# A change to a kernel

A Trainium2 kernel in Tile for eight cores. Each change is traced through the code before it is run; then its result is given, and at the end why.

## The inputs

From the reference program:

~~~python
kernel_name = 'mk_macaron_d1_jaxref_r8_fb1567'
~~~

The reference program's inputs, by name, type and shape, before any split over the cores:

~~~text
L0_attn_x: bfloat16 [4, 512, 128]
L0_attn_norm_w: bfloat16 [2, 128]
L0_attn_in_proj_w: bfloat16 [2, 512, 128]
L0_attn_conv_w: bfloat16 [2, 256, 4]
L0_attn_conv_b: bfloat16 [2, 256]
L0_attn_x_proj_w: bfloat16 [2, 40, 256]
L0_attn_dt_w: bfloat16 [2, 256, 8]
L0_attn_dt_b: bfloat16 [2, 256]
L0_attn_A_log: bfloat16 [2, 256, 16]
L0_attn_Dp: bfloat16 [2, 256]
L0_attn_out_w: bfloat16 [2, 128, 256]
L0_ffn_Wr: bfloat16 [128, 8]
L0_ffn_br: bfloat16 [8]
L0_ffn_W1: bfloat16 [8, 128, 512]
L0_ffn_b1: bfloat16 [8, 512]
L0_ffn_W2: bfloat16 [8, 512, 128]
L0_ffn_b2: bfloat16 [8, 128]
~~~

## The kernel

This version passes the check below.

~~~python
import numpy as np
from concourse import mybir, bass
from concourse.libnrt import PhysicalAddress
from concourse.replica_groups import (
    get_cc_xor_peer_info,
    get_dma_mask_from_physical,
    logical_to_physical_core_id,
)
BF = mybir.dt.bfloat16
F32 = mybir.dt.float32
HF = mybir.dt.float16
AF = mybir.ActivationFunctionType
OP = mybir.AluOpType
POOL = mybir.EngineType.Pool
EPS = 1e-5
LAG = 3
CH = [(0, 256), (256, 256)]
NCH = len(CH)
SEQ = 512
NTM = SEQ // 128
def input_shard_spec():
    return {
        "L0_attn_x": (("core_a", "core_b"), None, None),
        "L0_ffn_W1": ("hbm", None, None),
        "L0_ffn_b1": ("hbm", None),
        "L0_ffn_W2": ("hbm", None, None),
        "L0_ffn_b2": ("hbm", None),
        "L0_attn_dt_w": (None, "hbm", None),
        "L0_attn_dt_b": (None, "hbm"),
        "L0_attn_A_log": (None, "hbm", None),
        "L0_attn_Dp": (None, "hbm"),
        "L0_attn_out_w": (None, None, "hbm"),
    }
def _const_tables():
    p = np.arange(128)
    ident = np.eye(128)
    cm = ident - 1.0 / 128
    onesd = np.full((128, 128), 1.0 / 128)
    t = np.arange(192)
    dd = t[None, :] - p[:, None]
    toep = np.where(dd >= 0, 0.6 ** np.maximum(dd, 0), 0.0)
    z = np.zeros((128, 248))
    z[p, 120 + p % 8] = 1.0
    halfi = 0.5 * ident
    row0 = np.zeros((128, 128))
    row0[0] = 1.0
    rsel = np.zeros((128, 384))
    for n in range(16):
        for e in range(8):
            rsel[8 + n, 128 + n * 8 + e] = 1.0
            rsel[24 + n, 256 + n * 8 + e] = 1.0
    parts = dict(ident=ident, cm=cm, onesd=onesd, row0=row0, toep=toep, z=z, halfi=halfi, rsel=rsel)
    off, cols = {}, 0
    for k, v in parts.items():
        off[k] = (cols, v.shape[1])
        cols += v.shape[1]
    import ml_dtypes
    table = np.concatenate(list(parts.values()), axis=1).astype(ml_dtypes.bfloat16)
    f = np.zeros((128, 2 * NTM * 8), np.float32)
    f[:, : NTM * 8] = np.tile(np.array([0.0] + [1.0] * 7), NTM)
    f[:, NTM * 8 :] = np.tile(1.0 / np.arange(1, 9), NTM)
    return table, off, f
def kernel(tc, ins, outs):
    nc = tc.nc
    A = {k.replace("L0_attn_", "").replace("L0_ffn_", ""): v for k, v in ins.items()}
    def ap(name):
        h = A[name]
        return h[tuple(slice(None) for _ in h.shape)]
    out = outs[0]
    table, off, ftab = _const_tables()
    ctab = nc.inline_tensor(table, name="ctab")
    ftb = nc.inline_tensor(ftab, name="ftab")
    with tc.sbuf_pool(name="w", bufs=1) as wp, tc.sbuf_pool(name="s", bufs=2) as sp, tc.psum_pool(name="ps", bufs=2) as pp:
        uid = [0]
        def W(shape, dtype=BF, name=None):
            uid[0] += 1
            return wp.tile(shape, dtype, name=name or f"w{uid[0]}")
        def S(shape, dtype=BF, tag=None, bufs=2):
            uid[0] += 1
            return sp.tile(shape, dtype, name=f"{tag}_{uid[0]}", tag=tag, bufs=bufs)
        def PS(shape, tag):
            uid[0] += 1
            return pp.tile(shape, F32, name=f"ps_{tag}_{uid[0]}", tag=tag, bufs={"m": 3, "y": 1}.get(tag, 2))
        def mm(o, l, r, start, stop=False):
            return nc.tensor.matmul(o, l, r, start=start, stop=stop, skip_group_check=True).ins
        V, SC, G = nc.vector, nc.scalar, nc.gpsimd
        SETS = {
            AF.Ln: "natural_log_exp_and_others",
            AF.Exp: "natural_log_exp_and_others",
            AF.Silu: "silu_and_others",
            AF.Softplus: "softplus",
        }
        order = mybir.DependencyInfo(mybir.DependencyClass.NoSync, mybir.DependencyReason.DATA)
        grp = dict(set=None, load=None, members=[])
        def act(**kw):
            name = SETS[kw["func"]]
            if name != grp["set"]:
                ld = SC.preload_act_table_set(name).ins
                for m in grp["members"] + ([grp["load"]] if grp["load"] is not None else []):
                    tc.add_manual_dep(ld, m.name, order, reason="table order")
                grp.update(set=name, load=ld, members=[])
            i = SC.activation(**kw).ins
            tc.add_manual_dep(i, grp["load"].name, order, reason="table order")
            grp["members"].append(i)
            return i
        act_warm = W([128, 1], F32, name="act_warm")
        V.memset(act_warm[:], 1.0)
        act(out=act_warm[:], in_=act_warm[:], func=AF.Exp)
        wz = W([128, 128], name="wz")
        V.memset(wz[:], 0.0)
        pw = PS([128, 512], "y")
        for i in range(40):
            mm(pw[:, 0:128], wz[:], wz[:], True, True)
        xtok = W([128, 4, 128], name="xtok")
        C = W([128, table.shape[1]], name="ctb")
        FT = W([128, 2, NTM * 8], F32, name="ftb")
        W1 = W([128, 4, 512], name="W1")
        W2 = W([128, 4, 4, 128], name="W2")
        b1r = W([16, 128], name="b1r")
        b1c = W([128, 16], F32, name="b1c")
        b2r = W([1, 512], name="b2r")
        Wr = W([128, 8], name="Wr")
        brb = W([128, 8], name="brb")
        inw = W([128, 2, 3, 128], name="inw")
        cw = W([128, 2, 2, 4], name="cw")
        cbp = W([128, 2, 2], name="cbp")
        cbf = W([128, 2, 2], F32, name="cbf")
        dtbp = W([128, 2], name="dtbp")
        dtbf = W([128, 2], F32, name="dtbf")
        xpw = W([40, 2, 2, 128], name="xpw")
        dtw = W([128, 2, 8], name="dtw")
        alog = W([128, 2, 16], name="alog")
        Dp = W([128, 2], name="Dp")
        ow = W([128, 2, 128], name="ow")
        nw = W([128, 2], name="nw")
        pid = nc.sync.partition_id()
        hh = pid & 1
        own = hh * 128
        oth = 128 - own
        NE = off["toep"][0]
        x_ap = ap("x").rearrange("a (c p) d -> p (a c) d", p=128)
        nc.sync.dma_start(out=xtok[:], in_=x_ap)
        nc.scalar.dma_start(out=C[:, 0:NE], in_=ctab[:, 0:NE])
        nc.sync.dma_start(out=W1[:], in_=ap("W1").rearrange("e d f -> d e f"))
        nc.scalar.dma_start(out=b1r[:], in_=ap("b1").rearrange("e (c p) -> (e c) p", p=128))
        nc.gpsimd.dma_start(out=FT[:], in_=ftb[:, :])
        nc.sync.dma_start(out=Wr[:, 0:4], in_=ap("Wr")[:, bass.ds(hh * 4, 4)])
        nc.sync.dma_start(out=Wr[:, 4:8], in_=ap("Wr")[:, bass.ds(4 - hh * 4, 4)])
        nc.sync.dma_start(out=brb[:, 0:4], in_=ap("br")[bass.ds(hh * 4, 4)].partition_broadcast(128))
        nc.sync.dma_start(out=brb[:, 4:8], in_=ap("br")[bass.ds(4 - hh * 4, 4)].partition_broadcast(128))
        for i, o in enumerate([own, oth]):
            nc.sync.dma_start(out=cw[:, :, i, :], in_=ap("conv_w")[:, bass.ds(o, 128), :].rearrange("l e k -> e l k"))
        nc.sync.dma_start(out=b2r[:], in_=ap("b2").flatten().unsqueeze(0))
        nc.sync.dma_start(out=W2[:], in_=ap("W2").rearrange("e (c p) d -> p e c d", c=4))
        nc.sync.dma_start(out=C[:, NE:], in_=ctab[:, NE:])
        for i, o in enumerate([own, oth, own + 256]):
            nc.sync.dma_start(out=inw[:, :, i, :], in_=ap("in_proj_w")[:, bass.ds(o, 128), :].rearrange("l e d -> e l d"))
        for i, o in enumerate([own, oth]):
            nc.sync.dma_start(out=xpw[:, :, i, :], in_=ap("x_proj_w")[:, :, bass.ds(o, 128)].rearrange("l r e -> r l e"))
            nc.sync.dma_start(out=cbp[:, :, i], in_=ap("conv_b")[:, bass.ds(o, 128)].rearrange("l e -> e l"))
        nc.gpsimd.dma_start(out=alog[:], in_=ap("A_log").rearrange("l e n -> e l n"))
        nc.gpsimd.dma_start(out=nw[:], in_=ap("norm_w").rearrange("l d -> d l"))
        nc.gpsimd.dma_start(out=dtw[:], in_=ap("dt_w").rearrange("l e r -> e l r"))
        nc.gpsimd.dma_start(out=ow[:], in_=ap("out_w").rearrange("l d e -> d l e"))
        nc.gpsimd.dma_start(out=dtbp[:], in_=ap("dt_b").rearrange("l e -> e l"))
        nc.gpsimd.dma_start(out=Dp[:], in_=ap("Dp").rearrange("l e -> e l"))
        def K(name, a=None, b=None):
            o, n = off[name]
            return C[:, o + (a or 0) : o + (n if b is None else b)]
        I = K("ident")
        cst = W([128, 2], F32, name="cst")
        EPSC, EPS2C = (cst[:, i : i + 1] for i in range(2))
        V.memset(EPSC, EPS)
        V.memset(EPS2C, EPS * EPS)
        T = SEQ
        xT = W([128, T], name="xT")
        p1 = W([128, T], name="p1")
        pr1 = W([128, T], name="pr1")
        x1b = W([128, T], name="x1b")
        x0 = W([128, T], name="x0")
        xab = W([128, T], name="xab")
        xnp = [W([128, T + 3], HF, name=f"xnp{l}") for l in range(2)]
        po = [W([128, T], name=f"lpo{l}") for l in range(2)]
        pr = [W([128, T], name=f"lpr{l}") for l in range(2)]
        om = [W([128, w // 128, 128], name=f"om{c}") for c, (_, w) in enumerate(CH)]
        fin = [W([128, 8, w // 128, 128], name=f"fin{c}") for c, (_, w) in enumerate(CH)]
        for l in range(2):
            G.memset(xnp[l][:, 0:3], 0.0)
        dAb = [W([128, 16, w], F32, name=f"dA{c}") for c, (_, w) in enumerate(CH)]
        for c in range(NCH):
            V.memset(fin[c][:], 0.0)
        for d_ in dAb:
            G.memset(d_[:, :, 0:1], 0.0)
        Wk = W([128, 2, 2, 4, 128], HF, name="Wk")
        Wz = W([128, 2, 128], HF, name="Wz")
        xph = W([128, 2, 2, 384], HF, name="xph")
        owT = W([128, 2, 128], name="owT")
        Asel = W([128, 2, 16, 16, 8], name="Asel")
        dD = W([128, 2, 128], HF, name="dD")
        R = [W([40, 384], name=f"R{l}") for l in range(2)]
        ea = W([128, 2, 16], F32, name="ea")
        nea = W([128, 2, 16], name="nea")
        nwf = W([128, 2], F32, name="nwf")
        Dpf = W([128, 2], F32, name="Dpf")
        def prep_x():
            ps = PS([128, 512], "m")
            for i in range(4):
                mm(ps[:, i * 128 : (i + 1) * 128], xtok[:, i, :], I, True, True)
            V.tensor_copy(xT[:, 0:256], ps[:, 0:256])
            SC.copy(xT[:, 256:512], ps[:, 256:512])
        def prep_b1():
            ps = PS([128, 512], "m")
            mm(ps[:, 0:16], b1r[:], I[0:16, 0:16], True, True)
            V.tensor_copy(b1c[:], ps[:, 0:16])
        dgs = {}
        sqs = [None]
        last_ms = [None]
        first_r = []
        def prep_small():
            G.tensor_scalar(ea[:], alog[:], 85.0, None, OP.min)
            i_ = act(out=ea[:], in_=ea[:], func=AF.Exp)
            tc.add_manual_dep(i_, first_r[0].name, order, reason="normalization first")
            G.tensor_scalar(nea[:], ea[:], -1.0, None, OP.mult)
            G.tensor_copy(nwf[:], nw[:])
            G.tensor_copy(Dpf[:], Dp[:])
            G.tensor_copy(dtbf[:], dtbp[:])
            G.tensor_copy(cbf[:], cbp[:])
            for l in range(2):
                for hf in range(2):
                    dg = dgs[l, hf] = W([128, 4, 128], name=f"diag{l}{hf}")
                    G.tensor_tensor(
                        out=dg[:],
                        in0=I.unsqueeze(1).broadcast_to([128, 4, 128]),
                        in1=cw[:, l, hf, :].unsqueeze(2).broadcast_to([128, 4, 128]),
                        op=OP.mult,
                    )
            for l in range(2):
                G.memset(R[l][:, 0:128], 0.0)
                G.tensor_copy(R[l][:, 128:384], K("rsel")[0:40, 128:384])
                G.tensor_scalar(dD[:, l], I, Dpf[:, l : l + 1], None, OP.mult)
            for l in range(2):
                G.tensor_tensor(
                    out=Asel[:, l],
                    in0=I.rearrange("p (c e) -> p c e", e=8).unsqueeze(2).broadcast_to([128, 16, 16, 8]),
                    in1=nea[:, l].unsqueeze(1).unsqueeze(3).broadcast_to([128, 16, 16, 8]),
                    op=OP.mult,
                )
        def warm(n, ap_):
            pw_ = PS([128, 512], "y")
            for _ in range(n):
                i_ = mm(pw_[:], wz[:], ap_, True, True)
                tc.add_manual_dep(i_, last_ms[0].name, order, reason="statistics first")
        def prep_mamba(l):
            for hf in range(2):
                ps = PS([128, 512], "v" if hf else "A")
                mm(ps[:], inw[:, l, hf, :], dgs[l, hf][:].rearrange("p k e -> p (k e)"), True, True)
                wk = Wk[:, l, hf].rearrange("p k e -> p (k e)")
                if hf:
                    SC.activation(out=wk, in_=ps[:], func=AF.Copy, scale=nwf[:, l : l + 1])
                else:
                    V.tensor_scalar(wk, ps[:], nwf[:, l : l + 1], None, OP.mult)
            ps = PS([128, 512], "A")
            mm(ps[:, 0:128], inw[:, l, 2, :], I, True)
            mm(ps[:, 128:256], ow[:, l, :], I, False)
            mm(ps[0:8, 256:384], dtw[:, l, :], I, False, True)
            V.tensor_scalar(Wz[:, l, :], ps[:, 0:128], nwf[:, l : l + 1], None, OP.mult)
            V.tensor_copy(owT[:, l, :], ps[:, 128:256])
            V.tensor_copy(R[l][0:8, 0:128], ps[0:8, 256:384])
        def prep_xp(l, after=None):
            for hf in range(2):
                ps = PS([128, 512], "v" if hf else "A")
                mm(ps[:, 0:384], xpw[:, l, hf, :], R[l][:], True, True)
                i_ = V.tensor_copy(xph[:, l, hf, :], ps[:, 0:384]).ins
                if after is not None:
                    tc.add_manual_dep(i_, after.name, order, reason="chain first")
        def mean_sq(psx, TC, j=""):
            sq = S([128, TC], BF, "sq" + j, bufs=1 if j else 2)
            sqs[0] = sq
            SC.activation(out=sq[:], in_=psx, func=AF.Square)
            ms = PS([128, 512], "m")
            last_ms[0] = mm(ms[:, 0:TC], K("onesd"), sq[:], True, True)
            return ms
        def rsq(ms, scale, bias, tag, TC):
            lg = S([128, TC], F32, "lg" + ("J" if TC > 256 else ""), bufs=1 if TC > 256 else 2)
            r = S([128, TC], F32, tag, bufs=1 if TC > 256 else 2)
            act(out=lg[:], in_=ms[:, 0:TC], func=AF.Ln, scale=scale, bias=bias)
            act(out=r[:], in_=lg[:], func=AF.Exp, scale=-0.5)
            return r
        sems_i = [0]
        def swap(cc, dst, src):
            sem = cc.sems[sems_i[0]]
            sems_i[0] += 1
            for arm in tc.SwitchCoreId(engines=[POOL], n=128):
                info = get_cc_xor_peer_info(arm.logical, 1)
                cc.remote_dma(dst, src, remote_sem=sem, pid=info.peer_pid, routing_id=info.peer_routing_id, dma_engine_mask=info.peer_dma_mask)
            cc.wait_inc(sem, 16, acquire=[dst], expected_ns=1500)
        def entmax(xn, NT, nm):
            lgp = PS([128, 512], "m")
            for i in range(NT):
                mm(lgp[:, i * 8 : (i + 1) * 8], xn[:, i * 128 : (i + 1) * 128], Wr[:], i == 0, i == NT - 1)
            sh = [128, NT, 8]
            def E(tag, n=8):
                return S([128, NT, n], F32, "en_" + tag + nm, bufs=1 if nm else 2)
            def b8(a):
                return a.broadcast_to(sh)
            L, z, q, S1, q2, S2 = (E(t) for t in ("L", "z", "q", "S1", "q2", "S2"))
            V.tensor_tensor(out=L[:], in0=lgp[:, 0 : NT * 8].rearrange("p (n e) -> p n e", e=8), in1=brb[:].unsqueeze(1).broadcast_to(sh), op=OP.add)
            for i in range(NT):
                V.max(z[:, i, :], L[:, i, :])
            V.tensor_tensor(out=q[:], in0=z[:], in1=b8(z[:, :, 0:1]), op=OP.subtract)
            def fl(t):
                return t[:].rearrange("p n e -> p (n e)")
            a, u, r, tau, qL, p2 = (E(t) for t in ("a", "u", "r", "tau", "qL", "p2"))
            V.tensor_tensor_scan(fl(S1), FT[:, 0, 0 : NT * 8], fl(q), 0.0, OP.mult, OP.add)
            V.tensor_tensor(out=fl(q2), in0=fl(q), in1=fl(q), op=OP.mult)
            V.tensor_tensor(out=fl(a), in0=fl(S1), in1=FT[:, 1, 0 : NT * 8], op=OP.mult)
            V.tensor_tensor_scan(fl(S2), FT[:, 0, 0 : NT * 8], fl(q2), 0.0, OP.mult, OP.add)
            V.tensor_tensor(out=fl(u), in0=fl(a), in1=fl(S1), op=OP.mult)
            V.tensor_tensor(out=fl(u), in0=fl(u), in1=fl(S2), op=OP.subtract)
            V.scalar_tensor_tensor(out=fl(u), in0=fl(u), scalar=4.0, in1=FT[:, 1, 0 : NT * 8], op0=OP.add, op1=OP.mult)
            V.tensor_scalar(fl(u), fl(u), 4e-18, None, OP.max)
            act(out=fl(r), in_=fl(u), func=AF.Ln, scale=0.25)
            act(out=fl(r), in_=fl(r), func=AF.Exp, scale=0.5)
            V.tensor_tensor(out=qL[:], in0=L[:], in1=b8(z[:, :, 0:1]), op=OP.subtract)
            V.scalar_tensor_tensor(out=fl(tau), in0=fl(a), scalar=0.5, in1=fl(r), op0=OP.mult, op1=OP.subtract)
            V.scalar_tensor_tensor(out=fl(tau), in0=fl(q), scalar=0.5, in1=fl(tau), op0=OP.mult, op1=OP.min)
            tm, sm = (E(t, 1) for t in ("tm", "sm"))
            V.reduce_max(tm[:], tau[:], axis=mybir.AxisListType.X)
            V.scalar_tensor_tensor(out=qL[:], in0=qL[:], scalar=0.5, in1=b8(tm[:]), op0=OP.mult, op1=OP.subtract)
            for i in range(NT):
                V.scalar_tensor_tensor(out=p2[:, i], in0=qL[:, i], scalar=0.0, in1=qL[:, i], op0=OP.max, op1=OP.mult, accum_out=sm[:, i])
            V.reciprocal(sm[:], sm[:])
            g = S([128, NT, 8], F32, "en_g" + nm)
            V.scalar_tensor_tensor(out=g[:], in0=p2[:], scalar=0.5, in1=b8(sm[:]), op0=OP.mult, op1=OP.mult)
            V.scalar_tensor_tensor(out=fl(g), in0=fl(g), scalar=0.5e-9, in1=fl(g), op0=OP.is_gt, op1=OP.mult)
            return g
        def ffn_ln(srcs, t0, TC, nm):
            xn = S([128, TC], BF, "xnf" + nm)
            for o in range(0, TC, 256):
                w = min(256, TC - o)
                px = PS([128, 512], "m")
                for i, s in enumerate(srcs):
                    mm(px[:, 0:w], K("cm"), s[:, t0 + o : t0 + o + w], i == 0, i == len(srcs) - 1)
                ms = mean_sq(px[:, 0:w], w)
                r = rsq(ms, 1.0, EPSC, "r", w)
                V.tensor_tensor(out=xn[:, o : o + w], in0=px[:, 0:w], in1=r[:], op=OP.mult)
            return xn, entmax(xn, TC // 128, nm)
        def ffn_ln_tok():
            bs = S([128, NTM, 6], F32, "bst", bufs=1)
            mv = S([128, NTM, 2], F32, "bmv", bufs=1)
            rs = S([128, NTM], F32, "brs", bufs=1)
            xc = S([128, NTM, 128], BF, "bxc", bufs=1)
            xn = S([128, SEQ], BF, "xnf1", bufs=1)
            for i in range(NTM):
                V.bn_stats(bs[:, i, :], xtok[:, i, :])
            for i in range(NTM):
                V.bn_aggr(mv[:, i, :], bs[:, i, :])
            act(out=rs[:], in_=mv[:, :, 1], func=AF.Ln, bias=EPSC)
            first_r.append(act(out=rs[:], in_=rs[:], func=AF.Exp, scale=-0.5))
            ps = PS([128, 512], "m")
            for i in range(NTM):
                V.tensor_scalar(xc[:, i, :], xtok[:, i, :], mv[:, i, 0:1], rs[:, i : i + 1], OP.subtract, OP.mult)
                mm(ps[:, i * 128 : (i + 1) * 128], xc[:, i, :], I, i == 0, i == NTM - 1)
            V.tensor_copy(xn[:, 0:256], ps[:, 0:256])
            SC.copy(xn[:, 256:512], ps[:, 256:512])
            return xn, entmax(xn, NTM, "1")
        def ffn(srcs, c):
            t0, TC = CH[c]
            ffn_down(srcs, c, *ffn_up(srcs, t0, TC))
        def ffn_up(srcs, t0, TC, lnd=None):
            GC = 512 // TC
            xn, g = lnd or ffn_ln(srcs, t0, TC, "")
            EN = 4 * 256 // TC
            hs = [S([128, EN, 4, TC], BF, "hffn") for _ in range(4 // EN)]
            for e in range(4):
                for fp in range(4 // GC):
                    ps = PS([128, 512], "m" if lnd and fp % 2 else "A")
                    for k in range(GC):
                        f = fp * GC + k
                        mm(ps[:, k * TC : (k + 1) * TC], W1[:, e, f * 128 : (f + 1) * 128], xn[:], k == 0, k == GC - 1)
                    for k in range(GC):
                        f = fp * GC + k
                        dst, src, bias = hs[e // EN][:, e % EN, f, :], ps[:, k * TC : (k + 1) * TC], b1c[:, e * 4 + f : e * 4 + f + 1]
                        if (lnd or t0) and f == 3:
                            V.tensor_scalar(dst, src, bias, 0.0, OP.add, OP.max)
                        else:
                            SC.activation(out=dst, in_=src, func=AF.Relu, bias=bias)
            return g, hs, t0
        def ffn_down(srcs, c, g, hs, h0):
            t0, TC = CH[c]
            NT = TC // 128
            for i in range(NT):
                j = (t0 - h0) // 128 + i
                ps = PS([128, 4, 128], "v")
                mm(ps[:].rearrange("p e d -> p (e d)"), K("row0")[0:1, :], b2r[:], True)
                for e in range(4):
                    for f in range(4):
                        mm(ps[:, e, :], hs[0][:, e, f, j * 128 : (j + 1) * 128], W2[:, e, f, :], False, e == 3 and f == 3)
                og = S([128, 4, 128], BF, "og", bufs=4)
                V.tensor_tensor(out=og[:], in0=ps[:], in1=g[:, j, 0:4].unsqueeze(2).broadcast_to([128, 4, 128]), op=OP.mult)
                pps = PS([128, 512], "y" if i == 0 else "v")
                for e in range(4):
                    mm(pps[:, 0:128], I, og[:, e, :], e == 0)
                for k, s in enumerate(srcs):
                    mm(pps[:, 0:128], s[:, t0 + i * 128 : t0 + (i + 1) * 128], K("halfi"), False, k == len(srcs) - 1)
                SC.copy(om[c][:, i, :], pps[:, 0:128])
        def ffn1_down(g, hs, h0):
            pps = PS([128, 512], "y")
            for i in range(NTM):
                ps = PS([128, 4, 128], "v" if i < 2 else "A")
                mm(ps[:].rearrange("p e d -> p (e d)"), K("row0")[0:1, :], b2r[:], True)
                for e in range(4):
                    for f in range(4):
                        mm(ps[:, e, :], hs[e // 2][:, e % 2, f, i * 128 : (i + 1) * 128], W2[:, e, f, :], False, e == 3 and f == 3)
                og = S([128, 4, 128], BF, "og", bufs=4)
                V.tensor_tensor(out=og[:], in0=ps[:], in1=g[:, i, 0:4].unsqueeze(2).broadcast_to([128, 4, 128]), op=OP.mult)
                for e in range(4):
                    mm(pps[:, i * 128 : (i + 1) * 128], og[:, e, :], I, e == 0 and i == 0, e == 3 and i == NTM - 1)
            with tc.high_priority():
                SC.copy(p1[:, 0:256], pps[:, 0:256])
                V.tensor_copy(p1[:, 256:512], pps[:, 256:512])
        hprev = {}
        last_v = [None]
        uBprev = {}
        st = {}
        def pre_0():
            px = PS([128, 512], "m")
            for i, s in enumerate([xT, p1, pr1]):
                mm(px[:], K("cm"), s[:], i == 0, i == 2)
            ms = mean_sq(px[:], SEQ, "J")
            with tc.high_priority():
                warm(2, sqs[0][:])
                rn = rsq(ms, 1.0 + EPS, EPS2C, "rnJ", SEQ)
                for t0, TC in CH:
                    xi = V.tensor_tensor(out=xnp[0][:, 3 + t0 : 3 + t0 + TC], in0=px[:, t0 : t0 + TC], in1=rn[:, t0 : t0 + TC], op=OP.mult).ins
            prep_xp(1, xi)
            msb = S([128, SEQ], F32, "msJ", bufs=1)
            pxb = S([128, SEQ], F32, "pxJ", bufs=1)
            V.tensor_copy(pxb[:], px[:])
            V.tensor_copy(msb[:], ms[:])
            keep.extend([pxb, msb])
            pcs = [conv(0, c) for c in range(NCH)]
            xs = [silu(0, c, *pcs[c]) for c in range(NCH)]
            ds = [proj(0, c, xs[c]) for c in range(NCH)]
            return xs, ds
        keep = []
        def keep_x1():
            pxb, msb = keep
            r0 = rsq(msb, 1.0, EPSC, "rJ", SEQ)
            for t0, TC in CH:
                tt = slice(t0, t0 + TC)
                V.tensor_tensor(out=x0[:, tt], in0=pxb[:, tt], in1=r0[:, tt], op=OP.mult)
            p2 = PS([128, 512], "A")
            for i, s in enumerate([xT, p1, pr1]):
                mm(p2[:], I, s[:], i == 0, i == 2)
            SC.copy(x1b[:], p2[:])
        def pre_1(c):
            t0, TC = CH[c]
            tt = slice(t0, t0 + TC)
            px = PS([128, 512], "m")
            for i, s in enumerate([x0, po[0], pr[0]]):
                mm(px[:, 0:TC], I, s[:, tt], i == 0, i == 2)
            ms = mean_sq(px[:, 0:TC], TC)
            rn = rsq(ms, 1.0, EPSC, "rn", TC)
            V.tensor_tensor(out=xnp[1][:, 3 + t0 : 3 + t0 + TC], in0=px[:, 0:TC], in1=rn[:], op=OP.mult)
            SC.copy(xab[:, tt], px[:, 0:TC])
            xbz = silu(1, c, *conv(1, c))
            post(1, c, xbz, *proj(1, c, xbz))
        def conv(l, c):
            t0, TC = CH[c]
            xn = xnp[l]
            pc = PS([128, 2, TC], "m")
            for hf in range(2):
                for k in range(4):
                    mm(pc[:, hf, :], Wk[:, l, hf, k, :], xn[:, t0 + k : t0 + k + TC], hf == 0 and k == 0, hf == 1 and k == 3)
            pz = PS([128, 512], "m" if l else "v")
            mm(pz[:, 0:TC], Wz[:, l, :], xn[:, t0 + 3 : t0 + 3 + TC], True, True)
            return pc, pz
        def silu(l, c, pc, pz):
            t0, TC = CH[c]
            xbz = S([128, 3, TC], HF, "xbz")
            for hf in range(2):
                act(out=xbz[:, hf], in_=pc[:, hf], func=AF.Silu, bias=cbf[:, l, hf : hf + 1])
            act(out=xbz[:, 2], in_=pz[:, 0:TC], func=AF.Silu)
            return xbz
        def proj(l, c, xbz):
            t0, TC = CH[c]
            pd = PS([128, 2, TC], "m")
            for hf in range(2):
                mm(pd[:, 0, :], xph[:, l, hf, 0:128], xbz[:, hf, :], hf == 0)
            for hf in range(2):
                mm(pd[:, 1, :], xph[:, l, hf, 256:384], xbz[:, hf, :], False, hf == 1)
            dl = S([128, TC], BF, "dl")
            act(out=dl[:], in_=pd[:, 0, :], func=AF.Softplus, bias=dtbf[:, l : l + 1])
            return pd, dl
        def post(l, c, xbz, pd, dl, after=None):
            t0, TC = CH[c]
            NT = TC // 128
            Cr = S([128, TC], BF, "Cr")
            SC.copy(Cr[:], pd[:, 1, :])
            BT = S([128, NT, 128], BF, "BT")
            pb = PS([128, NT, 128], "m")
            for i in range(NT):
                ts = slice(i * 128, (i + 1) * 128)
                mm(pb[:, i, :], xbz[:, 0, ts], xph[:, l, 0, 128:256], i == 0)
                mm(pb[:, i, :], xbz[:, 1, ts], xph[:, l, 1, 128:256], False, i == NT - 1)
            SC.copy(BT[:], pb[:])
            u = S([128, TC], BF, "u")
            i_ = V.tensor_tensor(out=u[:], in0=dl[:], in1=xbz[:, 0], op=OP.mult).ins
            if after is not None:
                tc.add_manual_dep(i_, after.name, order, reason="chain first")
            pu = PS([128, NT, 128], "m")
            for i in range(NT):
                mm(pu[:, i, :], u[:, i * 128 : (i + 1) * 128], I, i == 0, i == NT - 1)
            uT = S([128, NT, 128], BF, "uT")
            V.tensor_copy(uT[:], pu[:])
            st[l, c] = (xbz, Cr, dl, uT, BT)
        last_uB = [None]
        def pre_b(l, c):
            t0, TC = CH[c]
            NT, GC = TC // 128, 512 // TC
            xbz, Cr, dl, uT, BT = st[l, c]
            uB = S([128, NT, 16, 16, 8], BF, "uB", bufs=3)
            for hf in range(2):
                for i in range(NT):
                    eng = G if hf == 1 and i == NT - 1 and (l, c) != (0, 1) else V
                    i_ = eng.tensor_tensor(
                        out=uB[:, i, hf * 8 : hf * 8 + 8],
                        in0=uT[:, i, hf * 64 : hf * 64 + 64].rearrange("p (c e) -> p c e", e=8).unsqueeze(2).broadcast_to([128, 8, 16, 8]),
                        in1=BT[:, i, :].rearrange("p (n e) -> p n e", e=8).unsqueeze(1).broadcast_to([128, 8, 16, 8]),
                        op=OP.mult,
                    ).ins
                    if eng is V:
                        last_uB[0] = i_
            hx = None
            if c > 0:
                ph = PS([128, 512], "m")
                for k in range(16):
                    mm(ph[:, k : k + 1], Asel[:, l, k].rearrange("p n e -> p (n e)"), dl[:, 0:1], k == 0, k == 15)
                hx = S([128, 16], F32, "hx")
                act(out=hx[:], in_=ph[:, 0:16], func=AF.Exp)
            dA = dAb[c]
            for cp in range(16 // GC):
                pa = PS([128, GC, TC], "A")
                for k in range(GC):
                    mm(pa[:, k, :], Asel[:, l, cp * GC + k].rearrange("p n e -> p (n e)"), dl[:], k == 0, k == GC - 1)
                act(out=dA[:, cp * GC : (cp + 1) * GC, 1:TC], in_=pa[:, :, 1:TC], func=AF.Exp)
            st[l, c] = (xbz, Cr, uB, dA, hx)
        def scan(l, c):
            t0, TC = CH[c]
            NT, GC = TC // 128, 512 // TC
            tt = slice(t0, t0 + TC)
            xbz, Cr, uB, dA, hx = st[l, c]
            hi = None
            if c > 0:
                hi = S([128, 16], BF, "hi")
                V.tensor_tensor(out=hi[:].unsqueeze(2), in0=hx[:].unsqueeze(2), in1=hprev[l], op=OP.mult)
            h = S([128, 16, TC], BF, "h")
            py = PS([128, 512], "y")
            mm(py[:, 0:TC], dD[:, l, :], xbz[:, 0, :], True)
            pend = []
            def ymm(cp, hC):
                for k in range(GC):
                    cc_ = cp * GC + k
                    i_ = mm(py[:, 0:TC], K("z", 120 - 8 * cc_, 248 - 8 * cc_), hC[:, k, :], False, cc_ == 15)
                    tc.add_manual_dep(i_, last_v[0].name, order, reason="values first")
            for cp in range(16 // GC):
                pv = PS([128, GC, TC], "v")
                cs = slice(cp * GC, (cp + 1) * GC)
                if c > 0:
                    for k in range(GC):
                        mm(pv[:, k, 0:64], uBprev[l][:, cp * GC + k].rearrange("p n e -> p (n e)"), K("toep", 128, 192), k == 0)
                    mm(pv[:, :, 0:1], I, hi[:, cs].unsqueeze(2), False)
                for k in range(GC):
                    for i in range(NT):
                        n = min(192, TC - i * 128)
                        last_v[0] = mm(pv[:, k, i * 128 : i * 128 + n], uB[:, i, cp * GC + k].rearrange("p n e -> p (n e)"), K("toep", 0, n), c == 0 and k == 0 and i == 0, k == GC - 1 and i == NT - 1)
                V.tensor_tensor_scan(
                    h[:, cs].rearrange("p a t -> p (a t)"), dA[:, cs].rearrange("p a t -> p (a t)"), pv[:].rearrange("p a t -> p (a t)"), 0.0, OP.mult, OP.add
                )
                hC = S([128, GC, TC], BF, "hC", bufs=6)
                (V if cp == 16 // GC - 1 else G).tensor_tensor(out=hC[:], in0=h[:, cs], in1=Cr[:].unsqueeze(1).broadcast_to([128, GC, TC]), op=OP.mult)
                pend.append((cp, hC))
                if cp >= LAG:
                    ymm(*pend.pop(0))
            for p_ in pend:
                ymm(*p_)
            hprev[l] = h[:, :, TC - 1 : TC]
            uBprev[l] = uB[:, NT - 1]
            yg = S([128, TC], BF, "yg")
            with tc.high_priority():
                V.tensor_tensor(out=yg[:], in0=py[:, 0:TC], in1=xbz[:, 2], op=OP.mult)
                mm(py[:, TC : 2 * TC], owT[:, l, :], yg[:], True, True)
                V.tensor_copy(po[l][:, tt], py[:, TC : 2 * TC])
        G8 = [list(range(8))]
        shared = [pr1[:], pr[0][:], pr[1][:]] + [f[:] for f in fin]
        with tc.collective(replica_groups=G8, shared_outs=shared, sems=4 * NCH) as cc:
            def sw(dst, src, c):
                swap(cc, dst[:, CH[c][0] : CH[c][0] + CH[c][1]], src[:, CH[c][0] : CH[c][0] + CH[c][1]])
            lnd = ffn_ln_tok()
            prep_b1()
            prep_small()
            up = ffn_up([xT], 0, SEQ, lnd)
            prep_x()
            ffn1_down(*up)
            swap(cc, pr1[:], p1[:])
            prep_mamba(0)
            prep_xp(0)
            prep_mamba(1)
            xs, ds = pre_0()
            post(0, 0, xs[0], *ds[0])
            pre_b(0, 0)
            post(0, 1, xs[1], *ds[1], after=last_uB[0])
            keep_x1()
            scan(0, 0)
            sw(pr[0], po[0], 0)
            pre_b(0, 1)
            pre_1(0)
            pre_b(1, 0)
            scan(0, 1)
            sw(pr[0], po[0], 1)
            pre_1(1)
            pre_b(1, 1)
            scan(1, 0)
            sw(pr[1], po[1], 0)
            F2 = [x1b, xab, po[1], pr[1]]
            up0 = ffn_up(F2, *CH[0])
            scan(1, 1)
            sw(pr[1], po[1], 1)
            outf = W([128, 4, SEQ // 128, 128], name="outf")
            fsem = cc.sems[sems_i[0] : sems_i[0] + NCH]
            def gather(c):
                for arm in tc.SwitchCoreId(engines=[POOL], n=128):
                    me = arm.logical
                    d = logical_to_physical_core_id(me - me % 8)
                    s = logical_to_physical_core_id(me)
                    pa_ = PhysicalAddress.from_phys(d)
                    cc.remote_dma(fin[c][:, me % 8], om[c][:], remote_sem=fsem[c], pid=pa_.pnc, routing_id=pa_.rid, dma_engine_mask=get_dma_mask_from_physical(s, d))
            def store(c):
                t0, TC = CH[c]
                NT = TC // 128
                for arm in tc.SwitchCoreId(engines=[POOL], n=128):
                    me = arm.logical
                    if me % 8 == 0:
                        n = 0
                        for r in range(8):
                            n += bin(get_dma_mask_from_physical(logical_to_physical_core_id(me + r), logical_to_physical_core_id(me))).count("1")
                        cc.wait_inc(fsem[c], n, acquire=[fin[c][:]])
                fv = fin[c][:].rearrange("p (b h) i d -> p b h i d", h=2)
                V.tensor_tensor(out=outf[:, :, t0 // 128 : t0 // 128 + NT, :], in0=fv[:, :, 0], in1=fv[:, :, 1], op=OP.add)
                for i in range(NT):
                    eng = nc.sync if i == 0 else nc.scalar
                    o = t0 + i * 128
                    eng.dma_start(out=out[:, o : o + 128, :].rearrange("b p d -> p b d"), in_=outf[:, :, o // 128, :])
            ffn_down(F2, 0, *up0)
            gather(0)
            ffn(F2, 1)
            gather(1)
            for c in range(NCH):
                store(c)
~~~

## The check

Each version is built for the chip and then run in the instruction-level simulator with its race detector on. The run must end, and the outputs must be finite and agree with the reference within bounds. A version can fail by a data race, a semaphore race, a deadlock, NaN or inf, wrong values, a read of memory that it has not written, or a refusal by the build. The simulator fills memory that was never written with NaN and refuses most reads of bytes that still belong to an earlier tile. Tile gives a tile its slot at its first write; tiles of one tag take their slots in the order in which the code first writes them, while other ready work may be reordered; a deadlock over slots is found when the kernel is built. The race detector takes semaphore waits and drains, with what follows from them, as order. Queue order serves between TensorE's matmuls and transposes, except in the row-tile case below; on another engine it does not order a compute instruction's write after an earlier compute instruction's read, whatever the distance. It also counts as data races, when nothing orders them, two engines on one PSUM bank and 32-partition quadrant, reads included; two matmuls from different row tiles of one tiling mode into one bank and quadrant; and two Pool instructions in which different Q7 cores both read or both write the same 16 partitions, the cores being counted from each operand's start partition. A wait on an engine's compute instruction covers its earlier compute instructions. Most reads of SBUF or PSUM bytes last written under another tensor's name are refused, padding included.

## Change 1, to the kernel above

~~~diff
--- before.py
+++ after.py
@@ -294,10 +294,14 @@
                 info = get_cc_xor_peer_info(arm.logical, 1)
                 cc.remote_dma(dst, src, remote_sem=sem, pid=info.peer_pid, routing_id=info.peer_routing_id, dma_engine_mask=info.peer_dma_mask)
             cc.wait_inc(sem, 16, acquire=[dst], expected_ns=1500)
+        def toks(i, NT, base, nm=""):
+            if nm:
+                return slice(base + i * 128, base + (i + 1) * 128)
+            return slice(base + i, base + NT * 128, NT)
         def entmax(xn, NT, nm):
             lgp = PS([128, 512], "m")
             for i in range(NT):
-                mm(lgp[:, i * 8 : (i + 1) * 8], xn[:, i * 128 : (i + 1) * 128], Wr[:], i == 0, i == NT - 1)
+                mm(lgp[:, i * 8 : (i + 1) * 8], xn[:, toks(i, NT, 0, nm)], Wr[:], i == 0, i == NT - 1)
             sh = [128, NT, 8]
             def E(tag, n=8):
                 return S([128, NT, n], F32, "en_" + tag + nm, bufs=1 if nm else 2)
@@ -374,14 +378,16 @@
             hs = [S([128, EN, 4, TC], BF, "hffn") for _ in range(4 // EN)]
             for e in range(4):
                 for fp in range(4 // GC):
-                    ps = PS([128, 512], "m" if lnd and fp % 2 else "A")
+                    ps = PS([128, 512], "m" if (lnd or t0) and fp % 2 else "A")
                     for k in range(GC):
                         f = fp * GC + k
                         mm(ps[:, k * TC : (k + 1) * TC], W1[:, e, f * 128 : (f + 1) * 128], xn[:], k == 0, k == GC - 1)
                     for k in range(GC):
                         f = fp * GC + k
                         dst, src, bias = hs[e // EN][:, e % EN, f, :], ps[:, k * TC : (k + 1) * TC], b1c[:, e * 4 + f : e * 4 + f + 1]
-                        if (lnd or t0) and f == 3:
+                        if t0 and f == 3:
+                            G.tensor_scalar(dst, src, bias, 0.0, OP.add, OP.max)
+                        elif lnd and f == 3:
                             V.tensor_scalar(dst, src, bias, 0.0, OP.add, OP.max)
                         else:
                             SC.activation(out=dst, in_=src, func=AF.Relu, bias=bias)
@@ -390,19 +396,18 @@
             t0, TC = CH[c]
             NT = TC // 128
             for i in range(NT):
-                j = (t0 - h0) // 128 + i
                 ps = PS([128, 4, 128], "v")
                 mm(ps[:].rearrange("p e d -> p (e d)"), K("row0")[0:1, :], b2r[:], True)
                 for e in range(4):
                     for f in range(4):
-                        mm(ps[:, e, :], hs[0][:, e, f, j * 128 : (j + 1) * 128], W2[:, e, f, :], False, e == 3 and f == 3)
+                        mm(ps[:, e, :], hs[0][:, e, f, toks(i, NT, t0 - h0)], W2[:, e, f, :], False, e == 3 and f == 3)
                 og = S([128, 4, 128], BF, "og", bufs=4)
-                V.tensor_tensor(out=og[:], in0=ps[:], in1=g[:, j, 0:4].unsqueeze(2).broadcast_to([128, 4, 128]), op=OP.mult)
+                V.tensor_tensor(out=og[:], in0=ps[:], in1=g[:, i, 0:4].unsqueeze(2).broadcast_to([128, 4, 128]), op=OP.mult)
                 pps = PS([128, 512], "y" if i == 0 else "v")
                 for e in range(4):
                     mm(pps[:, 0:128], I, og[:, e, :], e == 0)
                 for k, s in enumerate(srcs):
-                    mm(pps[:, 0:128], s[:, t0 + i * 128 : t0 + (i + 1) * 128], K("halfi"), False, k == len(srcs) - 1)
+                    mm(pps[:, 0:128], s[:, toks(i, NT, t0)], K("halfi"), False, k == len(srcs) - 1)
                 SC.copy(om[c][:, i, :], pps[:, 0:128])
         def ffn1_down(g, hs, h0):
             pps = PS([128, 512], "y")
@@ -648,10 +653,12 @@
                         cc.wait_inc(fsem[c], n, acquire=[fin[c][:]])
                 fv = fin[c][:].rearrange("p (b h) i d -> p b h i d", h=2)
                 V.tensor_tensor(out=outf[:, :, t0 // 128 : t0 // 128 + NT, :], in0=fv[:, :, 0], in1=fv[:, :, 1], op=OP.add)
-                for i in range(NT):
-                    eng = nc.sync if i == 0 else nc.scalar
-                    o = t0 + i * 128
-                    eng.dma_start(out=out[:, o : o + 128, :].rearrange("b p d -> p b d"), in_=outf[:, :, o // 128, :])
+                for b in range(0, 4, 2):
+                    eng = nc.sync if b == 0 else nc.scalar
+                    eng.dma_start(
+                        out=out[b : b + 2, t0 : t0 + TC, :].rearrange("b (p i) d -> p b (i d)", i=NT),
+                        in_=outf[:, b : b + 2, t0 // 128 : t0 // 128 + NT, :].rearrange("p b i d -> p b (i d)"),
+                    )
             ffn_down(F2, 0, *up0)
             gather(0)
             ffn(F2, 1)
~~~

### Trace

1. The diff, hunk by hunk.
 - Hunk 1 adds `toks(i, NT, base, nm)`: a contiguous 128-wide slice when `nm` is non-empty, else a slice of step NT. `entmax` uses it for the stationary operand of the router matmul.
 - Hunk 2, in `ffn_up`: the tag of `ps` becomes "m" on odd `fp` when `lnd or t0`, and the f == 3 Relu for `t0` nonzero moves from `V.tensor_scalar` to `G.tensor_scalar`. `dst` is `hs` in SBUF; `src` is `ps`.
 - Hunk 3, in `ffn_down`: drops `j`, reads `hs` and the residual sources through `toks`, and reads `g[:, i, 0:4]`.
 - Hunk 4, in `store`: two DMAs, each over two batches and all the chunk's tokens, replace one DMA per 128-token block.

2. Hunk 1, first trips. `ffn_ln_tok` calls `entmax(xn, NTM, "1")`, so `nm` is "1" and `toks(0, 4, 0, "1")` is 0:128, as before. `ffn_ln` from `ffn_up` passes `nm=""`, NT = 2: i = 0 gives slice(0, 256, 2), i = 1 gives slice(1, 256, 2). Each has 128 elements, since 1, 3, ..., 255 are 128 values. The stationary operand `xn[:, 1:256:2]` has step 2 in bf16, and starts at an element-aligned address. Is a step in the stationary operand legal? The Trainium skill's TensorE page allows a weight column step from -1,023 to 1,024 for fast weight load, "packed or strided". It closes.

3. Router rows. `lgp[:, 0:8]` now holds on partition p the logits of token 2p, and `lgp[:, 8:16]` those of token 2p+1. Hence `g[p, i]` belongs to token 2p+i. The rest of `entmax` works per partition and per n, so nothing else depends on the order. That change needs its consumers to agree; step 6 tests them.

4. Hunk 2, the engine. Who reaches the new branch? The call `ffn_up([xT], 0, SEQ, lnd)` has t0 = 0, so it takes `elif lnd and f == 3`, as before. `ffn_up(F2, *CH[0])` has t0 = 0 and `lnd` None: all SC, and tags all "A". `ffn(F2, 1)` does `t0, TC = CH[c]`, which is (256, 256), then `ffn_up(srcs, 256, 256)`: GC = 512 // 256 = 2, EN = 4, one `hs` tile. For e = 0, fp = 0: f = 0, 1, both on SC. For fp = 1: f = 2 on SC, and f = 3 enters `if t0 and f == 3:` and executes `G.tensor_scalar(dst, src, bias, 0.0, OP.add, OP.max)`. The same occurs for e = 1, 2, 3: four instructions.
 What is `src`? `ps[:, k * TC : (k + 1) * TC]` with k = 1, that is `ps[:, 256:512]`, and `ps = PS([128, 512], "m" ...)`. `PS` returns `pp.tile(shape, F32, ...)`, and `pp` is `tc.psum_pool(name="ps", bufs=2)`. So the input of a Pool instruction is in PSUM.

5. Does anything redirect it? `V, SC, G = nc.vector, nc.scalar, nc.gpsimd` binds G to the Pool engine explicitly; it is not `nc.any`, where the engine is picked. The other G calls of the kernel show SBUF operands only, among them `ea`, `alog`, `nea`, `dg`, `cw`, `R`, `Asel`, `uB` from `uT` and `BT` (both copied out of PSUM first), and `hC` from `h` and `Cr`. The Trainium skill's PSUM page states that GpSimd cannot touch PSUM at all and that a GpSimd op with a PSUM operand fails the back end's BIR verifier. The call is under a Python `if` with constants, so it is emitted on every build. This is a refusal by the build, independent of schedule.

6. Hunk 2, tags, and hunk 3. The "m" tag has 3 buffers, "A" 2. Odd `fp` with t0 = 256 is fp = 1, taking one "m" slot each for four tiles. At that point `lgp`, `px` and `ms` of `ffn_ln` have readers already written in code, so their slots can be released; no cycle shows.
 In `ffn_down`, c = 0: `up0` gives h0 = 0, t0 - h0 = 0; c = 1: h0 = 256, t0 - h0 = 0. `toks(1, 2, 0)` is slice(1, 256, 2), within `hs`'s TC = 256. `j` was (t0 - h0) // 128 + i = i in both cases, so `g[:, i, 0:4]` is the same element. The output partition p of `ps` is token 2p+i, matching `g` from step 3. The residual `s[:, toks(i, NT, t0)]` for c = 1, i = 1 is slice(257, 512, 2), 128 elements ending at 511, and names token 256+2p+1. All three agree, so `om[c][p, i]` is token t0+2p+i.

7. Hunk 4. Does the destination match? `out[b : b+2, t0 : t0+256, :]` rearranged "b (p i) d -> p b (i d)" with i = 2 gives row t0 + 2p + i, which is step 6's token. (i d) merges: i stride 128 elements, d stride 1. The source `outf[:, b:b+2, t0//128 : t0//128+2, :]`, with `outf` [128, 4, 4, 128], merges i and d as contiguous 256, b stride 512. Shapes are [128, 2, 256] on both sides. b takes 0 and 2, so all four batches are written once; partition is dim 0. Nothing is lost against the removed loop: both chunks still go through `wait_inc` and the `V.tensor_tensor` into `outf` first. This closes.

8. Weighing. The token permutation is consistent from router to store, and the slot and DMA changes hold. The one fault is the four `G.tensor_scalar` calls reading `ps`, a PSUM tile, on GpSimd. It is certain on every schedule and is met before any simulation, during the build. The forecast is that the build refuses the kernel over that operand.

Verdict before the run: the build refuses it (chance of passing: 2 in 100).

### Result

The version was refused by the build.

~~~text
ValueError: I-2349 (InstTensorScalarPtr): ins[0], tensor 'ps_m_367_2345', is in PSUM, which the Pool engine (nc.gpsimd) cannot read or write, and the compiler refuses it. Issue this instruction on nc.vector or nc.scalar, or give it a tensor in SBUF
~~~

## Trying a fix

Step 4 found it: `ins[0]` of I-2349, tensor `ps_m_367_2345`, is the `src` slice of an "m" tile in PSUM, read by `G.tensor_scalar` when `t0` is 256 and `f == 3`. While its input is in PSUM, that line must name an engine with PSUM access; VectorE keeps the Relu off ScalarE.

~~~diff
--- before.py
+++ after.py
@@ -387,5 +387,5 @@
                         dst, src, bias = hs[e // EN][:, e % EN, f, :], ps[:, k * TC : (k + 1) * TC], b1c[:, e * 4 + f : e * 4 + f + 1]
                         if t0 and f == 3:
-                            G.tensor_scalar(dst, src, bias, 0.0, OP.add, OP.max)
+                            V.tensor_scalar(dst, src, bias, 0.0, OP.add, OP.max)
                         elif lnd and f == 3:
                             V.tensor_scalar(dst, src, bias, 0.0, OP.add, OP.max)
~~~

VectorE may read PSUM and write `hs` in SBUF, so all four Pool reads of PSUM are gone; no other `G` call has a PSUM operand. ScalarE and VectorE share one bank of `ps`, as the passing kernel already had, and Tile orders them. What remains is what the refusal hid: the stepped stationary operands, the "m" slots and the two merged stores. Their index arithmetic agrees from router to output, so a pass is likely. Chance of passing: 90 in 100.

The patched version passed the check.

The run confirms the refusal is gone and that nothing it hid fails the check; the patched version was not run on a chip. The patch cures the fault and adds no order beyond the printed kernel's. It gives up the move of four Relus to Pool, keeping the stepped tokens, the "m" tag and the new stores, none of them tested alone. Sending the Relu to `SC` would be another cure.

## Why change 1 failed

The deciding rule is that Pool has no access to PSUM. The message states it, and so does the Trainium skill's PSUM page, which adds that the back end's verifier fails such an operand. Before the change `if (lnd or t0) and f == 3:` led to `V.tensor_scalar`, and VectorE may read PSUM, so the same operand was legal there.

On a chip. The build refuses this version, so no program exists and nothing reaches a chip.

The trace in hindsight. Step 4 decided it by following `ffn(F2, 1)` to f = 3 and to the pool that holds the input. Step 5 closed the escape that another engine might be picked. The recounts hold: four Pool calls, 128 columns in each stepped slice, and two store DMAs per chunk covering four batches.

The patched version keeps the stepped token order, the "m" tag on odd `fp` and the new stores, so its run settles the doubts of steps 2, 3, 6 and 7 in the check's terms, for the hunks together. Step 6's remark on slots leaned on code order without tracing each release; that run also shows no slot deadlock. The trace named no second fault, and none appeared.

To carry over. When an instruction is moved to `nc.gpsimd`, trace each operand, inputs and output alike, back to the pool that allocated it: one that lies in a PSUM tile is refused at build.
